# A change to a kernel

A Trainium2 kernel in Tile for eight cores. Each change is traced through the code before it is run; then its result is given, and at the end why.

## The inputs

From the reference program:

~~~python
kernel_name = 'mk_prb_d1_jaxref_r2_9d93a5'
~~~

The reference program's inputs, by name, type and shape, before any split over the cores:

~~~text
L0_attn_x: bfloat16 [2, 4096, 512]
L0_attn_A_ssm: bfloat16 [512, 16]
L0_attn_B_ssm: bfloat16 [512, 16]
L0_attn_C_ssm: bfloat16 [512, 16]
L0_attn_D_ssm: bfloat16 [512]
L0_attn_scale1: bfloat16 [512]
L0_attn_scale2: bfloat16 [512]
L0_attn_w1: bfloat16 [512, 2048]
L0_attn_b1: bfloat16 [2048]
L0_attn_w2: bfloat16 [2048, 512]
L0_attn_b2: bfloat16 [512]
L0_ffn_w_gate: bfloat16 [1408, 512]
L0_ffn_w_up: bfloat16 [1408, 512]
L0_ffn_w_down: bfloat16 [512, 1408]
~~~

## The kernel

This version passes the check below. Lines that stand in the diff are not repeated here, as marked.

~~~python
# ... lines 1 to 3 stand in the diff
from concourse.libnrt import (
    PhysicalAddress,
    get_dma_mask_from_physical,
    logical_to_physical_core_id,
)
BF = mybir.dt.bfloat16
F32 = mybir.dt.float32
U16 = mybir.dt.uint16
ALU = mybir.AluOpType
AF = mybir.ActivationFunctionType
AX = mybir.AxisListType.X
ET = mybir.EngineType
ALL = [list(range(8))]
def input_shard_spec():
    all8 = ("core_a", "core_b", "hbm")
    return {
        "L0_attn_x": ("core_a", ("core_b", "hbm"), None),
        "L0_attn_A_ssm": (all8, None),
        "L0_attn_B_ssm": (all8, None),
        "L0_attn_C_ssm": (all8, None),
        "L0_attn_D_ssm": (all8,),
        "L0_attn_scale1": (all8,),
        "L0_ffn_w_gate": ("core_a", ("core_b", "hbm")),
        "L0_ffn_w_up": ("core_a", ("core_b", "hbm")),
        "L0_ffn_w_down": (all8, None),
    }
def _consts():
    eye = np.eye(128, dtype=np.float32)
    mats = np.zeros((128, 128 + 128 + 8 + 512), np.float32)
    mats[:, 0:128] = eye
    mats[:, 128:256] = eye[::-1]
    for p in range(128):
# ... lines 36 to 50 stand in the diff
    ins = {k: full(v) for k, v in ins.items()}
    outs = [full(o) for o in outs]
    V, S, G, PE = nc.vector, nc.scalar, nc.gpsimd, nc.tensor
    x_d = ins["L0_attn_x"][0]
    out = outs[0].rearrange("b s d -> (b s) d")
    mats_np, f_np = _consts()
    mats_d = nc.inline_tensor(mats_np)
    f_d = nc.inline_tensor(f_np)
    kr_d = nc.dram_tensor("kr_d", [256, 64], BF)
    land = nc.dram_tensor("land_d", [8, 8, 128, 512], BF)
    from contextlib import ExitStack
# ... lines 62 to 355 stand in the diff
                phys = lambda k: logical_to_physical_core_id(arm.logical - rank + k, node, trn_type="TRN2")
                if rank:
                    root = phys(0)
                    pa = PhysicalAddress.from_phys(root)
                    cc.remote_dma(land[c, rank], o[:], remote_sem=cc.sems[c], pid=pa.pnc, routing_id=pa.rid, dma_engine_mask=get_dma_mask_from_physical(arm.pa.phys, root))
                else:
                    if c == 0:
                        cc.wait_entry_barrier(synchronizes=[land[:]])
                    tot = sum(bin(get_dma_mask_from_physical(phys(k), arm.pa.phys)).count("1") for k in range(1, 8))
                    cc.wait_inc(cc.sems[c], tot, acquire=[land[c]])
# ... lines 366 to 388 stand in the diff
~~~

## The check

Each version is built for the chip and then run in the instruction-level simulator with its race detector on. The run must end, and the outputs must be finite and agree with the reference within bounds. A version can fail by a data race, a semaphore race, a deadlock, NaN or inf, wrong values, a read of memory that it has not written, or a refusal by the build. The simulator fills memory that was never written with NaN and refuses most reads of bytes that still belong to an earlier tile. Tile gives a tile its slot at its first write; tiles of one tag take their slots in the order in which the code first writes them, while other ready work may be reordered; a deadlock over slots is found when the kernel is built.

## Change 1, to the kernel above

~~~diff
--- before.py
+++ after.py
@@ -1,3 +1,4 @@
+import ml_dtypes
 import numpy as np
 import concourse.bass as bass
 from concourse import mybir
@@ -36,15 +37,20 @@
         mats[p, 256 + p // 16] = 1.0
         for m in range(8):
             mats[p, 264 + m * 64:264 + (m + 1) * 64] = 1.0 if m == p // 16 else 0.0
-    f = np.zeros((128, 8 + 128 + 129 + 128), np.float32)
+    f = np.zeros((128, 20 + 128 + 129 + 128), np.float32)
     f[:, 0] = -np.arange(128)
-    f[:, 1] = 1e-5
-    f[:, 2] = 1e-6
+    f[:, 2:4] = -1.0 / 512
+    f[:, 4:6] = 1.0 / 512
+    f[:, 6:8] = 1e-5
+    f[:, 8:10] = 1e-6
+    f[:, 10:14] = -0.5
+    f[:, 14] = -1.0
+    f[:, 15] = 1.0
     dt = np.exp(np.linspace(np.log(0.001), np.log(0.1), 16)).astype(np.float32)
-    f[:, 8:136] = np.tile(dt, 8)[None]
-    f[:, 136:265] = -np.arange(129, dtype=np.float32)[None]
-    f[:, 265:393] = eye
-    return mats, f
+    f[:, 20:148] = np.tile(dt, 8)[None]
+    f[:, 148:277] = -np.arange(129, dtype=np.float32)[None]
+    f[:, 277:405] = eye
+    return mats.astype(ml_dtypes.bfloat16), f
 def kernel(tc, ins, outs):
     nc = tc.nc
     full = lambda t: t[tuple(slice(None) for _ in t.shape)]
@@ -62,294 +68,331 @@
     with ExitStack() as es:
         P = es.enter_context(tc.sbuf_pool(name="main", bufs=1))
         ps = es.enter_context(tc.psum_pool(name="ps", bufs=1))
+        es.enter_context(tc.manual_schedule(engines={ET.PE, ET.DVE, ET.Activation, ET.Pool, ET.SP}))
         def psum(tag, shape, dt=F32):
             bufs = {"gu": 4, "tp": 2, "mm": 2}[tag]
             return ps.tile(shape, dt, tag=tag, name=tag, bufs=bufs)
-        def T(shape, dt=BF, name=None, pool=None, **kw):
-            return (pool or P).tile(shape, dt, name=name, **kw)
-        wraw = T([88, 2, 8, 128], name="wraw")
-        nc.sync.dma_start(out=wraw[:, 0], in_=ins["L0_ffn_w_gate"].rearrange("(p n) h -> p n h", n=8))
-        nc.scalar.dma_start(out=wraw[:, 1], in_=ins["L0_ffn_w_up"].rearrange("(p n) h -> p n h", n=8))
+        def T(shape, dt=BF, name=None, tag=None, bufs=1):
+            return P.tile(shape, dt, name=name, tag=tag or name, bufs=bufs)
+        TT, TS = V.tensor_tensor, V.tensor_scalar
+        GT = G.tensor_tensor
+        act = S.activation
+        wraw = T([88, 2, 2, 4, 128], name="wraw", tag="w1")
+        for a, k in enumerate(("w_gate", "w_up")):
+            (nc.sync, nc.scalar)[a].dma_start(out=wraw[:, :, a], in_=ins[f"L0_ffn_{k}"].rearrange("(u p n) h -> p u n h", u=2, n=4))
         xs = T([128, 8, 512], name="xs")
         xv = x_d.rearrange("(c p) d -> p c d", p=128)
-        nc.sync.dma_start(out=xs[:, 0:4], in_=xv[:, 0:4])
-        nc.scalar.dma_start(out=xs[:, 4:8], in_=xv[:, 4:8])
+        cm = T([128, mats_np.shape[1]], name="cm")
         cf = T([128, f_np.shape[1]], F32, name="cf")
-        nc.sync.dma_start(out=cf[:], in_=f_d[:, :])
-        cm = T([128, mats_np.shape[1]], name="cm")
-        nc.gpsimd.dma_start(out=cm[:], in_=mats_d[:, :])
+        nc.sync.dma_start(out=xs[:, 0:2], in_=xv[:, 0:2])
+        nc.scalar.dma_start(out=cf[:], in_=f_d[:, :])
+        nc.scalar.dma_start(out=cm[:], in_=mats_d[:, :])
+        nc.sync.dma_start(out=xs[:, 2:4], in_=xv[:, 2:4])
+        nc.sync.dma_start(out=xs[:, 4:8], in_=xv[:, 4:8])
         ident, flip, mask8 = cm[:, 0:128], cm[:, 128:256], cm[:, 256:264]
         maskx = cm[:, 264:776]
-        negj, epsln, epsrms = cf[:, 0:1], cf[:, 1:2], cf[:, 2:3]
-        dtr = cf[:, 8:136]
-        iota, idf = cf[:, 136:265], cf[:, 265:393]
+        negj = cf[:, 0:1]
+        cneg, c512, ceps, ceps6, chalf = (cf[:, 2 * i:2 * i + 2] for i in range(1, 6))
+        cm1, c1 = cf[:, 14:15], cf[:, 15:16]
+        dtr = cf[:, 20:148]
+        iota, idf = cf[:, 148:277], cf[:, 277:405]
         abc = T([8, 3, 128], name="abc")
         for i, k in enumerate("ABC"):
-            nc.sync.dma_start(out=abc[:, i], in_=ins[f"L0_attn_{k}_ssm"].rearrange("(g m) n -> g (m n)", m=8))
+            G.dma_start(out=abc[:, i], in_=ins[f"L0_attn_{k}_ssm"].rearrange("(g m) n -> g (m n)", m=8))
         s1g = T([8, 8], name="s1g")
-        nc.sync.dma_start(out=s1g[:], in_=ins["L0_attn_scale1"].rearrange("(g m) -> g m", m=8))
+        G.dma_start(out=s1g[:], in_=ins["L0_attn_scale1"].rearrange("(g m) -> g m", m=8))
         ds = T([1, 2, 64], name="ds")
-        nc.sync.dma_start(out=ds[:, 0], in_=ins["L0_attn_D_ssm"].unsqueeze(0))
-        nc.sync.dma_start(out=ds[:, 1], in_=ins["L0_attn_scale1"].unsqueeze(0))
-        vec20 = T([20, 128], name="vec20")
-        nc.sync.dma_start(out=vec20[0:16, :], in_=ins["L0_attn_b1"].rearrange("(f p) -> f p", p=128))
-        nc.sync.dma_start(out=vec20[16:20, :], in_=ins["L0_attn_scale2"].rearrange("(f p) -> f p", p=128))
-        b2b = T([128, 512], name="b2b")
-        nc.sync.dma_start(out=b2b[:], in_=ins["L0_attn_b2"].unsqueeze(0).broadcast_to([128, 512]))
-        wdraw = T([64, 1408], name="wdraw")
-        nc.sync.dma_start(out=wdraw[:], in_=ins["L0_ffn_w_down"])
-        nhalf = T([128, 8], F32, name="nhalf")
-        G.memset(nhalf[:], -0.5)
-        def scales(amax, np_, n, tag, pool, bufs=1):
-            s = pool.tile([128, n], BF, name=f"s_{tag}", bufs=bufs)
-            r32 = pool.tile([128, n], F32, name=f"r32_{tag}", bufs=bufs)
-            r = pool.tile([128, n], BF, name=f"r_{tag}", bufs=bufs)
-            V.tensor_scalar(s[0:np_], amax, 1.0 / 6.0, 1e-12, op0=ALU.mult, op1=ALU.max)
-            V.reciprocal(r32[0:np_], s[0:np_])
-            V.tensor_copy(r[0:np_], r32[0:np_])
+        G.dma_start(out=ds[:, 0], in_=ins["L0_attn_D_ssm"].unsqueeze(0))
+        G.dma_start(out=ds[:, 1], in_=ins["L0_attn_scale1"].unsqueeze(0))
+        abrd = T([128, 1024], name="abrd", tag="sc0", bufs=2)
+        G.dma_start(out=abrd[:], in_=ins["L0_attn_A_ssm"].rearrange("d n -> (d n)").unsqueeze(0).broadcast_to([128, 1024]))
+        wgu_t = T([128, 2, 8, 704], name="wgu", tag="wgu")
+        wgu = [wgu_t[:, u] for u in range(2)]
+        xnp = T([128, 8, 4, 16, 8], name="xnp")
+        xqT = T([128, 4, 1024], name="xqT")
+        us = T([128, 8, 8, 64], name="us", tag="us")
+        ur = T([128, 8, 512], name="ur", tag="ur")
+        vp = T([128, 8, 8, 128], name="vp", tag="big1")
+        G.memset(vp[:].rearrange("p a b c -> p (a b c)").bitcast(mybir.dt.uint32), 0)
+        D0 = T([128, 8, 2, 32], F32, name="D0", tag="hT7")
+        kr = T([128, 2, 64], name="kr")
+        si = T([128, 8, 2, 32], name="si")
+        G.memset(kr[:, 1], 0.0)
+        G.memset(D0[:], 0.0)
+        G.memset(si[:], 0.0)
+        def scales(amax, np_, n, tag, bufs=1):
+            s = T([128, n], name=f"s_{tag}", bufs=bufs)
+            r = T([128, n], name=f"r_{tag}", bufs=bufs)
+            TS(s[0:np_], amax, 1.0 / 6.0, 1e-12, op0=ALU.mult, op1=ALU.max)
+            with nc.allow_low_precision("block scale reciprocal"):
+                V.reciprocal(r[0:np_], s[0:np_])
             return s, r
-        def round4(xr, m, np_):
-            V.tensor_scalar(m.bitcast(U16), xr.bitcast(U16), 0x7FFF, None, op0=ALU.bitwise_and)
-            V.tensor_scalar(m, m, 64.0, 96.0, op0=ALU.mult, op1=ALU.max)
-            V.tensor_tensor(xr, xr, m, op=ALU.add)
-            V.tensor_tensor(xr, xr, m, op=ALU.subtract)
-        wgu = [T([128, 8, 704], name=f"wgu{u}") for u in range(2)]
-        wd = T([128, 8, 704], name="wd")
-        yr = T([128, 8, 512], name="yr")
-        xn = T([128, 8, 512], name="xn")
-        xqT = T([128, 4, 1024], name="xqT")
-        with tc.sbuf_pool(name="early", bufs=1) as E:
-            wam = T([88, 2, 64], F32, name="wam", pool=E)
-            V.tensor_reduce(wam[:].rearrange("p a b -> p (a b)"), wraw[:].rearrange("p a n (b j) -> p (a n b) j", j=16), axis=AX, op=ALU.max, apply_absolute_value=True)
-            ws, wr = scales(wam[:].rearrange("p a b -> p (a b)"), 88, 128, "w", E)
-            wx = T([88, 2048], name="wx", pool=E)
-            wm = T([88, 2048], name="wm", pool=E)
-            wq = T([88, 2, 8, 128], name="wq", pool=E)
-            V.tensor_tensor(wx[:].rearrange("p (b j) -> p b j", j=16), wraw[:].rearrange("p a n (b j) -> p (a n b) j", j=16), wr[0:88].unsqueeze(2).broadcast_to([88, 128, 16]), op=ALU.mult)
-            round4(wx[:], wm[:], 88)
-            V.tensor_tensor(wq[:].rearrange("p a n (j b) -> p (a n) b j", b=8), wx[:].rearrange("p (a b j) -> p a b j", b=8, j=16), ws[0:88].rearrange("p (a b) -> p a b", b=8).unsqueeze(3).broadcast_to([88, 16, 8, 16]), op=ALU.mult)
-            wT = T([128, 2, 2, 16, 22], name="wT", pool=E)
+        def round4(xr, m):
+            TS(m.bitcast(U16), xr.bitcast(U16), 0x7FFF, None, op0=ALU.bitwise_and)
+            TS(m, m, 64.0, 96.0, op0=ALU.mult, op1=ALU.max)
+            TT(xr, xr, m, op=ALU.add)
+            TT(xr, xr, m, op=ALU.subtract)
+        def gather(dst, src):
+            with tc.collective(replica_groups=ALL, shared_outs=[dst], sems=1) as cc:
+                inc = cc.remote_dma_broadcast_einops(dst, src, remote_sem=cc.sems[0], repeat="R p f -> S p R f")
+                cc.wait_inc(cc.sems[0], inc, acquire=[dst])
+        def exchange(dst, src):
+            with tc.collective(replica_groups=ALL, shared_outs=[dst], sems=1) as cc:
+                inc = cc.remote_dma_broadcast_einops(dst, src, remote_sem=cc.sems[0], rearrange="R p S f -> S p R f")
+                cc.wait_inc(cc.sems[0], inc, acquire=[dst])
+        def w_quant(u):
+            raw = wraw[:, u].rearrange("p a n (b j) -> p (a n b) j", j=16)
+            wam = T([88, 64], F32, name="wam", bufs=2)
+            V.tensor_reduce(wam[:], raw, axis=AX, op=ALU.max, apply_absolute_value=True)
+            s, r = scales(wam[:], 88, 64, "w", 2)
+            wx = T([88, 1024], name="wx", tag="sc0", bufs=2)
+            wm = T([88, 1024], name="wm", tag="sc1", bufs=2)
+            wq = T([88, 1024], name="wq", tag="sc2", bufs=2)
+            TT(wx[:].rearrange("p (b j) -> p b j", j=16), raw, r[0:88].unsqueeze(2).broadcast_to([88, 64, 16]), op=ALU.mult)
+            round4(wx[:], wm[:])
+            TT(wq[:].rearrange("p (c j b) -> p c b j", b=8, j=16), wx[:].rearrange("p (c b j) -> p c b j", b=8, j=16), s[0:88].rearrange("p (c b) -> p c b", b=8).unsqueeze(3).broadcast_to([88, 8, 8, 16]), op=ALU.mult)
+            return wq
+        def w_send(u, wq):
+            wT = T([128, 2, 16, 22], name="wT", tag=("hT3", "hT2")[u])
+            tp = psum("tp", [128, 2, 4, 88], BF)
             for a in range(2):
-                tp = psum("tp", [128, 8, 88], BF)
-                for n in range(8):
-                    PE.transpose(tp[:, n], wq[:, a, n, :], ident[0:88, 0:88])
-                for u in range(2):
-                    S.copy(wT[:, u, a].rearrange("p (jj n) b -> p jj n b", jj=2), tp[:, :, u * 44:(u + 1) * 44].rearrange("p n (b jj) -> p jj n b", jj=2))
-            for u in range(2):
-                with tc.collective(replica_groups=ALL, shared_outs=[wgu[u][:]], sems=1) as cc:
-                    inc = cc.remote_dma_broadcast_einops(wgu[u][:], wT[:, u].rearrange("p a j b -> p (a j b)"), remote_sem=cc.sems[0], repeat="R p f -> S p R f")
-                    cc.wait_inc(cc.sems[0], inc, acquire=[wgu[u][:]])
-            mv = T([128, 8, 2], F32, name="mv", pool=E)
-            st = T([128, 8, 6], F32, name="st", pool=E)
-            rstd = T([128, 8], F32, name="rstd", pool=E)
-            ru = T([128, 8], F32, name="ru", pool=E)
-            tmp8 = T([128, 8], F32, name="tmp8", pool=E)
-            us = T([128, 8, 8, 64], name="us", pool=E)
-            for h in range(2):
-                hs = slice(4 * h, 4 * h + 4)
-                for c in range(4 * h, 4 * h + 4):
-                    V.bn_stats(st[:, c], xs[:, c])
-                    V.bn_aggr(mv[:, c], st[:, c])
-                var = mv[:, hs, 1]
-                V.tensor_scalar(rstd[:, hs], var, 1e-5, None, op0=ALU.add)
-                G.tensor_tensor(rstd[:, hs], rstd[:, hs], nhalf[:, 0:4], op=ALU.pow)
-                V.tensor_tensor(tmp8[:, hs], rstd[:, hs], rstd[:, hs], op=ALU.mult)
-                V.tensor_tensor(tmp8[:, hs], tmp8[:, hs], var, op=ALU.mult)
-                V.tensor_scalar(tmp8[:, hs], tmp8[:, hs], 1e-6, None, op0=ALU.add)
-                G.tensor_tensor(ru[:, hs], tmp8[:, hs], nhalf[:, 0:4], op=ALU.pow)
-                V.tensor_tensor(ru[:, hs], ru[:, hs], rstd[:, hs], op=ALU.mult)
-                for c in range(4 * h, 4 * h + 4):
-                    un = E.tile([128, 512], BF, name="un", bufs=2)
-                    V.tensor_scalar(un[:], xs[:, c], mv[:, c, 0:1], ru[:, c:c + 1], op0=ALU.subtract, op1=ALU.mult)
-                    fp = psum("mm", [128, 512])
-                    PE.matmul(fp[:], flip, un[:], start=True, stop=True)
-                    S.copy(us[:, :, c, :], fp[:].rearrange("p (s m) -> p s m", s=8))
-                    V.tensor_scalar(xn[:, c], xs[:, c], mv[:, c, 0:1], rstd[:, c:c + 1], op0=ALU.subtract, op1=ALU.mult)
-            ur = T([128, 8, 512], name="ur", pool=E)
-            with tc.collective(replica_groups=ALL, shared_outs=[ur[:]], sems=1) as cc:
-                inc = cc.remote_dma_broadcast_einops(ur[:], us[:].rearrange("p s c m -> p s (c m)"), remote_sem=cc.sems[0], rearrange="R p S f -> S p R f")
-                cc.wait_inc(cc.sems[0], inc, acquire=[ur[:]])
-            ea = T([8, 128], F32, name="ea", pool=E)
-            ac = T([8, 2, 128], F32, name="ac", pool=E)
-            om = T([8, 128], F32, name="om", pool=E)
-            rea = T([8, 128], F32, name="rea", pool=E)
-            S.activation(ea[:], abc[:, 0], AF.Exp)
-            V.tensor_tensor(ac[:, 0], ea[:], dtr[0:8], op=ALU.mult)
-            S.activation(om[:], ac[:, 0], AF.Exp, scale=-1.0)
-            V.tensor_scalar(om[:], om[:], -1.0, 1.0, op0=ALU.mult, op1=ALU.add)
-            V.reciprocal(rea[:], ea[:])
-            V.tensor_tensor(om[:], om[:], rea[:], op=ALU.mult)
-            V.tensor_tensor(om[:], om[:], abc[:, 1], op=ALU.mult)
-            V.tensor_tensor(om[:], om[:], abc[:, 2], op=ALU.mult)
-            V.tensor_tensor(ac[:, 1].rearrange("g (m n) -> g m n", n=16), om[:].rearrange("g (m n) -> g m n", n=16), s1g[:].unsqueeze(2).broadcast_to([8, 8, 16]), op=ALU.mult)
-            arow_p = psum("tp", [128, 2, 8])
+                for n in range(4):
+                    PE.transpose(tp[:, a, n], wq[:, (a * 4 + n) * 128:(a * 4 + n + 1) * 128], ident[0:88, 0:88])
+            for a in range(2):
+                S.copy(wT[:, a].rearrange("p (pp n) b -> p n pp b", n=4), tp[:, a].rearrange("p n (b pp) -> p n pp b", pp=4))
+            gather(wgu[u], wT[:].rearrange("p a j b -> p (a j b)"))
+        sx = T([128, 8], F32, name="sx")
+        nm = T([128, 8], F32, name="nm")
+        vs = T([128, 8], F32, name="vs")
+        rstd = T([128, 8], F32, name="rstd")
+        kk = T([128, 8], F32, name="kk")
+        nb = T([128, 8], F32, name="nb")
+        def ln_sum(g):
+            for c in (2 * g, 2 * g + 1):
+                junk = T([128, 512], name="junk", bufs=2)
+                act(junk[:], xs[:, c], AF.Identity, accum_out=sx[:, c:c + 1])
+            q = slice(2 * g, 2 * g + 2)
+            GT(nm[:, q], sx[:, q], cneg, op=ALU.mult)
+        def ln_sq(g):
+            for c in (2 * g, 2 * g + 1):
+                junk = T([128, 512], name="junk", bufs=2)
+                act(junk[:], xs[:, c], AF.Square, bias=nm[:, c:c + 1], accum_out=vs[:, c:c + 1])
+            q = slice(2 * g, 2 * g + 2)
+            GT(vs[:, q], vs[:, q], c512, op=ALU.mult)
+            GT(rstd[:, q], vs[:, q], ceps, op=ALU.add)
+            GT(rstd[:, q], rstd[:, q], chalf, op=ALU.pow)
+            GT(nb[:, q], nm[:, q], rstd[:, q], op=ALU.mult)
+        fks = {}
+        def ln_k(g):
+            q = slice(2 * g, 2 * g + 2)
+            GT(kk[:, q], rstd[:, q], rstd[:, q], op=ALU.mult)
+            GT(kk[:, q], kk[:, q], vs[:, q], op=ALU.mult)
+            GT(kk[:, q], kk[:, q], ceps6, op=ALU.add)
+            GT(kk[:, q], kk[:, q], chalf, op=ALU.pow)
+            for c in (2 * g, 2 * g + 1):
+                fks[c] = T([128, 128], name="fk", bufs=4)
+                GT(fks[c][:], flip, kk[:, c:c + 1].broadcast_to([128, 128]), op=ALU.mult)
+        def ln_xn(g):
+            for c in (2 * g, 2 * g + 1):
+                act(xnp[:, c].rearrange("p k j b -> p k b j"), xs[:, c].rearrange("p (k b j) -> p k b j", b=8, j=16), AF.Identity, bias=nb[:, c:c + 1], scale=rstd[:, c:c + 1])
+        xn_nat = lambda c: xnp[:, c].rearrange("p k j b -> p k b j")
+        def flips(g):
+            for c in (2 * g, 2 * g + 1):
+                fp = psum("mm", [128, 512])
+                PE.matmul(fp[:], fks[c][:], xnp[:, c].rearrange("p k j b -> p (k j b)"), start=True, stop=True)
+                S.copy(us[:, :, c, :].rearrange("p (k s) (b j) -> p k s b j", s=2, j=16), fp[:].rearrange("p (k j s b) -> p k s b j", k=4, j=16, s=2))
+        def x_quant(g):
+            cs = slice(2 * g, 2 * g + 2)
+            xam = T([128, 64], F32, name="xam", bufs=2)
+            V.tensor_reduce(xam[:].rearrange("p (k b) -> p k b", b=8), xnp[:, cs].rearrange("p c k j b -> p (c k) b j"), axis=AX, op=ALU.max, apply_absolute_value=True)
+            s, r = scales(xam[:], 128, 64, "x", 2)
+            xr = T([128, 1024], name="xr", tag="sc0", bufs=2)
+            xm = T([128, 1024], name="xm", tag="sc1", bufs=2)
+            xrv = xr[:].rearrange("p (k j b) -> p k j b", j=16, b=8)
+            bc = lambda t: t[:].rearrange("p (k b) -> p k b", b=8).unsqueeze(2).broadcast_to([128, 8, 16, 8])
+            TT(xrv, xnp[:, cs].rearrange("p c k j b -> p (c k) j b"), bc(r), op=ALU.mult)
+            round4(xr[:], xm[:])
+            TT(xrv, xrv, bc(s), op=ALU.mult)
+            return xr
+        def x_tr(g, xr):
+            tp = psum("tp", [128, 2, 4, 128], BF)
+            for i in range(8):
+                PE.transpose(tp[:, i // 4, i % 4], xr[:, i * 128:(i + 1) * 128], ident)
+            S.copy(xqT[:, :, g * 256:(g + 1) * 256].rearrange("p k (c t) -> p c k t", c=2), tp[:])
+        ea = T([8, 128], F32, name="ea")
+        ac = T([8, 2, 128], F32, name="ac")
+        om = T([8, 128], F32, name="om")
+        rea = T([8, 128], F32, name="rea")
+        arow = T([128, 2, 8], F32, name="arow")
+        dA128 = T([128, 8], F32, name="dA128")
+        mc = T([128, 8, 8], name="mc")
+        dsum = T([1, 64], name="dsum")
+        ek = T([128, 8, 130], name="ek", tag="hT5")
+        abx = T([128, 1024], F32, name="abx", tag="yr")
+        toep = T([128, 128, 64], name="toep", tag="big0")
+        def par_a():
+            act(ea[:], abc[:, 0], AF.Exp)
+            GT(ac[:, 0], ea[:], dtr[0:8], op=ALU.mult)
+            act(om[:], ac[:, 0], AF.Exp, scale=-1.0)
+            act(abx[:], abrd[:], AF.Exp)
+            GT(rea[:], ea[:], cm1[0:8].broadcast_to([8, 128]), op=ALU.pow)
+            GT(om[:], c1[0:8].broadcast_to([8, 128]), om[:], op=ALU.subtract)
+            GT(om[:], om[:], rea[:], op=ALU.mult)
+            GT(om[:], om[:], abc[:, 1], op=ALU.mult)
+            GT(om[:], om[:], abc[:, 2], op=ALU.mult)
+            GT(ac[:, 1].rearrange("g (m n) -> g m n", n=16), om[:].rearrange("g (m n) -> g m n", n=16), s1g[:].unsqueeze(2).broadcast_to([8, 8, 16]), op=ALU.mult)
+            GT(dsum[:], ds[:, 0], ds[:, 1], op=ALU.mult)
+        def par_b():
+            arow_p = psum("mm", [128, 2, 8])
             for i in range(2):
                 PE.transpose(arow_p[:, i], ac[:, i], idf[0:8, 0:8])
-            arow = T([128, 2, 8], F32, name="arow", pool=E)
-            V.tensor_copy(arow[:], arow_p[:])
-            dA128 = T([128, 8], F32, name="dA128", pool=E)
-            S.activation(dA128[:], arow[:, 0], AF.Exp, scale=-128.0)
-            D0 = T([128, 8, 2, 32], F32, name="D0", pool=E)
-            G.memset(D0[:], 0.0)
-            G.tensor_copy(D0[:, :, :, 1:32], dA128[:].unsqueeze(2).unsqueeze(3).broadcast_to([128, 8, 2, 31]))
-            mc = T([128, 8, 8], name="mc", pool=E)
-            V.tensor_tensor(mc[:], mask8.unsqueeze(1).broadcast_to([128, 8, 8]), arow[:, 1].unsqueeze(2).broadcast_to([128, 8, 8]), op=ALU.mult)
-            dsum = T([1, 64], name="dsum", pool=E)
-            V.tensor_tensor(dsum[:], ds[:, 0], ds[:, 1], op=ALU.mult)
-            ek = T([128, 8, 130], name="ek", pool=E)
+            S.copy(arow[:], arow_p[:])
+            act(dA128[:], arow[:, 0], AF.Exp, scale=-128.0)
+            GT(mc[:], mask8.unsqueeze(1).broadcast_to([128, 8, 8]), arow[:, 1].unsqueeze(2).broadcast_to([128, 8, 8]), op=ALU.mult)
             for g in range(8):
-                S.activation(ek[:, g, 0:129], iota, AF.Exp, scale=arow[:, 0, g:g + 1])
-            kp = psum("tp", [128, 64])
+                act(ek[:, g, 0:129], iota, AF.Exp, scale=arow[:, 0, g:g + 1])
+            kp = psum("mm", [128, 64])
             for g in range(8):
                 PE.matmul(kp[:, 8 * g:8 * g + 8], ek[:, g, 0:128], mc[:, g], start=(g == 0), stop=False)
                 PE.matmul(kp[:, 8 * g:8 * g + 8], ident[0:1, :], dsum[:, 8 * g:8 * g + 8], start=False, stop=(g == 7))
-            kr = T([128, 2, 64], name="kr", pool=E)
-            G.memset(kr[:, 1], 0.0)
-            V.tensor_copy(kr[:, 0], kp[:])
+            S.copy(kr[:, 0], kp[:])
             nc.sync.dma_start(out=kr_d[0:127, :], in_=kr[0:127, 1])
             nc.sync.dma_start(out=kr_d[127:255, :], in_=kr[:, 0])
-            toep = T([128, 128, 64], name="toep", pool=E)
             nc.sync.dma_start(out=toep[:].rearrange("p i m -> p (i m)"), in_=bass.AP(kr_d[:, :].tensor, 0, [[64, 128], [1, 8192]]))
-            abrd = T([128, 1024], name="abrd", pool=E)
-            a_flat = ins["L0_attn_A_ssm"].rearrange("d n -> (d n)")
-            nc.scalar.dma_start(out=abrd[:], in_=a_flat.unsqueeze(0).broadcast_to([128, 1024]))
-            abx = T([128, 1024], F32, name="abx", pool=E)
-            S.activation(abx[:], abrd[:], AF.Exp)
-            V.tensor_tensor(abx[:].rearrange("p (g q) -> p g q", q=128), abx[:].rearrange("p (g q) -> p g q", q=128), dtr.unsqueeze(1).broadcast_to([128, 8, 128]), op=ALU.mult)
-            vp = T([128, 8, 8, 128], name="vp", pool=E)
-            G.memset(vp[:].rearrange("p a b c -> p (a b c)").bitcast(mybir.dt.uint32), 0)
+        def par_c():
+            av = abx[:].rearrange("p (g q) -> p g q", q=128)
+            GT(av, av, dtr.unsqueeze(1).broadcast_to([128, 8, 128]), op=ALU.mult)
             vpa = vp[:]
             vdiag = bass.AP(vpa.tensor, vpa.offset, [list(vpa.ap[0]), [1024, 8], [144, 8], [1, 16]])
-            S.activation(vdiag, abx[:].rearrange("p (g m n) -> p g m n", m=8, n=16), AF.Exp, scale=negj)
-            ucols = ur[:].rearrange("p r (c m) -> p m (r c)", m=64)
+            act(vdiag, abx[:].rearrange("p (g m n) -> p g m n", m=8, n=16), AF.Exp, scale=negj)
+            G.tensor_copy(D0[:, :, :, 1:32], dA128[:].unsqueeze(2).unsqueeze(3).broadcast_to([128, 8, 2, 31]))
+        ucols = ur[:].rearrange("p r (c m) -> p m (r c)", m=64)
+        so = T([128, 512], F32, name="so", tag="hT6")
+        sm = T([128, 8, 8, 64], name="sm", tag="wd")
+        def states():
             zp = psum("mm", [128, 8, 64])
             for g in range(8):
                 for m in range(8):
                     PE.matmul(zp[:, g], vp[:, g, m], ucols[:, 8 * g + m], start=(g == 0 and m == 0), stop=(g == 7 and m == 7))
-            so = T([128, 512], F32, name="so", pool=E)
             V.tensor_tensor_scan(so[:], D0[:].rearrange("p a b c -> p (a b c)"), zp[:].rearrange("p a b -> p (a b)"), 0.0, op0=ALU.mult, op1=ALU.add)
-            si = T([128, 8, 2, 32], name="si", pool=E)
-            G.memset(si[:], 0.0)
             sov = so[:].rearrange("p (g b c) -> p g b c", g=8, b=2)
             for b in range(2):
-                V.tensor_tensor(si[:, :, b, 1:32], sov[:, :, b, 0:31], arow[:, 1].unsqueeze(2).broadcast_to([128, 8, 31]), op=ALU.mult)
-            sm = T([128, 8, 8, 64], name="sm", pool=E)
-            ys = T([128, 8, 8, 64], name="ys", pool=E)
+                TT(si[:, :, b, 1:32], sov[:, :, b, 0:31], arow[:, 1].unsqueeze(2).broadcast_to([128, 8, 31]), op=ALU.mult)
+            for g in range(8):
+                TT(sm[:, g], si[:, g].rearrange("p b c -> p (b c)").unsqueeze(1).broadcast_to([128, 8, 64]), maskx.rearrange("p (m c) -> p m c", m=8), op=ALU.mult)
+        def apply(ys, gs):
             ysv = ys[:].rearrange("p s c m -> p m (s c)")
-            for g in range(8):
-                V.tensor_tensor(sm[:, g], si[:, g].rearrange("p b c -> p (b c)").unsqueeze(1).broadcast_to([128, 8, 64]), maskx.rearrange("p (m c) -> p m c", m=8), op=ALU.mult)
-                yp = psum("gu", [128, 8, 64])
+            for g in gs:
+                yp = psum("mm", [128, 8, 64])
                 for m in range(8):
                     PE.matmul(yp[:, m], toep[:, :, 8 * g + m], ucols[:, 8 * g + m], start=(m == 0), stop=False)
                 PE.matmul(yp[:].rearrange("p m c -> p (m c)"), ek[:, g, 1:129], sm[:, g].rearrange("p m c -> p (m c)"), start=False, stop=True)
                 S.copy(ysv[:, 8 * g:8 * g + 8], yp[:])
-            with tc.collective(replica_groups=ALL, shared_outs=[yr[:]], sems=1) as cc:
-                inc = cc.remote_dma_broadcast_einops(yr[:], ys[:].rearrange("p s c m -> p s (c m)"), remote_sem=cc.sems[0], rearrange="R p S f -> S p R f")
-                cc.wait_inc(cc.sems[0], inc, acquire=[yr[:]])
-            xam = T([128, 8, 32], F32, name="xam", pool=E)
-            for c2 in range(4):
-                cs = slice(2 * c2, 2 * c2 + 2)
-                V.tensor_reduce(xam[:, cs].rearrange("p c b -> p (c b)"), xn[:, cs].rearrange("p c (b j) -> p (c b) j", j=16), axis=AX, op=ALU.max, apply_absolute_value=True)
-                s, r = scales(xam[:, cs].rearrange("p c b -> p (c b)"), 128, 64, "x", E, bufs=2)
-                xr = E.tile([128, 1024], BF, name="xr", bufs=2)
-                xm = E.tile([128, 1024], BF, name="xm", bufs=2)
-                xrv = xr[:].rearrange("p (k j b) -> p k j b", j=16, b=8)
-                V.tensor_tensor(xrv, xn[:, cs].rearrange("p c (k b j) -> p (c k) j b", b=8, j=16), r[:].rearrange("p (k b) -> p k b", b=8).unsqueeze(2).broadcast_to([128, 8, 16, 8]), op=ALU.mult)
-                round4(xr[:], xm[:], 128)
-                V.tensor_tensor(xrv, xrv, s[:].rearrange("p (k b) -> p k b", b=8).unsqueeze(2).broadcast_to([128, 8, 16, 8]), op=ALU.mult)
-                tp = psum("tp", [128, 2, 4, 128], BF)
-                for i in range(8):
-                    PE.transpose(tp[:, i // 4, i % 4], xr[:, i * 128:(i + 1) * 128], ident)
-                S.copy(xqT[:, :, c2 * 256:(c2 + 1) * 256].rearrange("p k (c t) -> p c k t", c=2), tp[:])
-            dam = T([64, 88], F32, name="dam", pool=E)
-            V.tensor_reduce(dam[:], wdraw[:].rearrange("p (b j) -> p b j", j=16), axis=AX, op=ALU.max, apply_absolute_value=True)
-            s, r = scales(dam[:], 64, 88, "d", E)
-            dx = T([64, 1408], name="dx", pool=E)
-            dm = T([64, 1408], name="dm", pool=E)
-            dq = T([64, 1408], name="dq", pool=E)
-            V.tensor_tensor(dx[:].rearrange("p (b j) -> p b j", j=16), wdraw[:].rearrange("p (b j) -> p b j", j=16), r[0:64].unsqueeze(2).broadcast_to([64, 88, 16]), op=ALU.mult)
-            round4(dx[:], dm[:], 64)
-            V.tensor_tensor(dq[:].rearrange("p (h j b) -> p h b j", h=4, j=16), dx[:].rearrange("p (h b j) -> p h b j", h=4, j=16), s[0:64].rearrange("p (h b) -> p h b", h=4).unsqueeze(3).broadcast_to([64, 4, 22, 16]), op=ALU.mult)
-            wdT = T([128, 11, 64], name="wdT", pool=E)
+        def wd_quant():
+            dq = []
+            for h in range(2):
+                raw = wdraw[:, h * 704:(h + 1) * 704].rearrange("p (b j) -> p b j", j=16)
+                dam = T([64, 44], F32, name="dam", bufs=2)
+                V.tensor_reduce(dam[:], raw, axis=AX, op=ALU.max, apply_absolute_value=True)
+                s, r = scales(dam[:], 64, 44, "d", 2)
+                dx = T([64, 704], name="dx", tag="sc0", bufs=2)
+                dm = T([64, 704], name="dm", tag="sc1", bufs=2)
+                dh = T([64, 704], name="dq", tag="sc2", bufs=2)
+                TT(dx[:].rearrange("p (b j) -> p b j", j=16), raw, r[0:64].unsqueeze(2).broadcast_to([64, 44, 16]), op=ALU.mult)
+                round4(dx[:], dm[:])
+                TT(dh[:].rearrange("p (h j b) -> p h b j", h=2, j=16), dx[:].rearrange("p (h b j) -> p h b j", h=2, j=16), s[0:64].rearrange("p (h b) -> p h b", h=2).unsqueeze(3).broadcast_to([64, 2, 22, 16]), op=ALU.mult)
+                dq.append(dh)
+            return dq
+        def wd_send(dq):
+            wdT = T([128, 11, 64], name="wdT")
             tp = psum("tp", [128, 11, 64], BF)
             for i in range(11):
-                PE.transpose(tp[:, i], dq[:, i * 128:(i + 1) * 128], ident[0:64, 0:64])
+                if i == 5:
+                    PE.transpose(tp[0:64, 5], dq[0][:, 640:704], ident[0:64, 0:64])
+                    PE.transpose(tp[64:128, 5], dq[1][:, 0:64], ident[0:64, 0:64])
+                elif i < 5:
+                    PE.transpose(tp[:, i], dq[0][:, i * 128:(i + 1) * 128], ident[0:64, 0:64])
+                else:
+                    PE.transpose(tp[:, i], dq[1][:, i * 128 - 704:i * 128 - 576], ident[0:64, 0:64])
             S.copy(wdT[:], tp[:])
-            with tc.collective(replica_groups=ALL, shared_outs=[wd[:]], sems=1) as cc:
-                inc = cc.remote_dma_broadcast_einops(wd[:], wdT[:].rearrange("p a b -> p (a b)"), remote_sem=cc.sems[0], repeat="R p f -> S p R f")
-                cc.wait_inc(cc.sems[0], inc, acquire=[wd[:]])
-        L = es.enter_context(tc.sbuf_pool(name="late", bufs=1, reuse_waits="tile"))
-        w1 = T([128, 4, 2048], name="w1", pool=L)
-        nc.sync.dma_start(out=w1[:], in_=ins["L0_attn_w1"].rearrange("(k p) f -> p k f", p=128))
-        w2 = T([128, 16, 512], name="w2", pool=L)
-        nc.sync.dma_start(out=w2[:], in_=ins["L0_attn_w2"].rearrange("(f p) d -> p f d", p=128))
-        vp20 = psum("tp", [128, 20], BF)
-        PE.transpose(vp20[:], vec20[:], ident[0:20, 0:20])
-        bs = T([128, 20], F32, name="bs", pool=L)
-        V.tensor_copy(bs[:], vp20[:])
-        h2T = T([128, 4, 1024], name="h2T", pool=L)
-        res = T([128, 8, 512], name="res", pool=L)
-        ss = T([128, 8], F32, name="ss", pool=L)
-        r2 = T([128, 8], F32, name="r2", pool=L)
-        hT = T([128, 8, 11, 128], name="hT", pool=L)
-        gT = T([128, 2, 16, 512], name="gT", pool=L)
+            gather(wd[:], wdT[:].rearrange("p a b -> p (a b)"))
+        hs, hTs = {}, {}
         def gate_up(c):
-            h = L.tile([128, 1408], BF, name="h", bufs=3)
+            h = hs[c] = T([128, 1408], name="h", bufs=5)
             for q in range(4):
-                half, u = q // 2, q % 2
+                half, u = q % 2, q // 2
                 gp = psum("gu", [128, 352])
                 up = psum("gu", [128, 352])
                 for a, pt in enumerate((gp, up)):
                     for k in range(4):
                         PE.matmul(pt[:], xqT[:, k, c * 128:(c + 1) * 128], wgu[u][:, half * 4 + k, a * 352:(a + 1) * 352], start=(k == 0), stop=(k == 3))
-                sg = L.tile([128, 352], BF, name="sg", bufs=4)
-                S.activation(sg[:], gp[:], AF.Silu)
-                V.tensor_tensor(h[:, q * 352:(q + 1) * 352], sg[:], up[:], op=ALU.mult)
-            return h
-        def quant_h(c, h):
-            hm = L.tile([128, 1408], BF, name="hm", bufs=2)
-            am = L.tile([128, 88], F32, name="am", bufs=2)
+                sg = T([128, 352], name="sg", bufs=4)
+                act(sg[:], gp[:], AF.Silu)
+                ub = T([128, 352], name="ub", bufs=4)
+                S.copy(ub[:], up[:])
+                qq = half * 2 + u
+                TT(h[:, qq * 352:(qq + 1) * 352], sg[:], ub[:], op=ALU.mult)
+        def h_quant(c):
+            h = hs[c]
+            hm = T([128, 1408], name="hm", tag="sc1", bufs=2)
+            am = T([128, 88], F32, name="am", bufs=2)
             V.tensor_reduce(am[:], h[:].rearrange("p (q j b) -> p q b j", q=4, j=16), axis=AX, op=ALU.max, apply_absolute_value=True)
-            s, r = scales(am[:], 128, 88, "h", L, bufs=2)
+            s, r = scales(am[:], 128, 88, "h", bufs=2)
             hv = h[:].rearrange("p (q j b) -> p q j b", q=4, j=16)
             bc = lambda t: t[:].rearrange("p (q b) -> p q b", q=4).unsqueeze(2).broadcast_to([128, 4, 16, 22])
-            V.tensor_tensor(hv, hv, bc(r), op=ALU.mult)
-            round4(h[:], hm[:], 128)
-            G.tensor_tensor(hv, hv, bc(s), op=ALU.mult)
+            TT(hv, hv, bc(r), op=ALU.mult)
+            round4(h[:], hm[:])
+            GT(hv, hv, bc(s), op=ALU.mult)
+        def h_tr(c):
+            h = hs[c]
+            hT = hTs[c] = T([128, 11, 128], name=f"hT{c}")
             for lo, n in ((0, 6), (6, 5)):
                 tp = psum("tp", [128, n, 128], BF)
                 for i in range(n):
                     PE.transpose(tp[:, i], h[:, (lo + i) * 128:(lo + i + 1) * 128], ident)
-                S.copy(hT[:, c, lo:lo + n], tp[:])
-        def a_norm(c):
-            x1 = L.tile([128, 512], BF, name="x1", bufs=2)
-            V.tensor_tensor(x1[:].rearrange("p (r m) -> p r m", m=64), xn[:, c].rearrange("p (r m) -> p r m", m=64), yr[:].rearrange("p r (c m) -> p c r m", m=64)[:, c], op=ALU.add)
-            sq = L.tile([128, 512], BF, name="sq", bufs=2)
-            S.activation(sq[:], x1[:], AF.Square, accum_out=ss[:, c:c + 1])
-            V.tensor_scalar(r2[:, c:c + 1], ss[:, c:c + 1], 1.0 / 512, 1e-6, op0=ALU.mult, op1=ALU.add)
-            G.tensor_tensor(r2[:, c:c + 1], r2[:, c:c + 1], nhalf[:, 0:1], op=ALU.pow)
-            G.tensor_tensor(res[:, c], xs[:, c], b2b[:], op=ALU.add)
-            G.tensor_tensor(res[:, c], res[:, c], x1[:], op=ALU.add)
-            h2 = L.tile([128, 512], BF, name="h2", bufs=2)
-            V.tensor_scalar(h2[:], x1[:], r2[:, c:c + 1], None, op0=ALU.mult)
-            tp = psum("tp", [128, 4, 128], BF)
+                S.copy(hT[:, lo:lo + n], tp[:])
+        ss = T([128, 8], F32, name="ss")
+        r2 = T([128, 8], F32, name="r2")
+        def a_norm(hf):
+            x1s, h2s = [], []
+            cs = range(4 * hf, 4 * hf + 4)
+            for c in cs:
+                x1 = T([128, 512], name="x1", bufs=4)
+                x1s.append(x1)
+                TT(x1[:].rearrange("p (k r b j) -> p k r b j", k=4, r=2, j=16), xnp[:, c].rearrange("p k j (r b) -> p k r b j", r=2), yr[:].rearrange("p (k r) (c b j) -> p c k r b j", r=2, c=8, j=16)[:, c], op=ALU.add)
+                junk = T([128, 512], name="junk", bufs=2)
+                act(junk[:], x1[:], AF.Square, accum_out=ss[:, c:c + 1])
+            sl = slice(4 * hf, 4 * hf + 4)
+            GT(r2[:, sl], ss[:, sl], cf[:, 4:5].broadcast_to([128, 4]), op=ALU.mult)
+            GT(r2[:, sl], r2[:, sl], cf[:, 8:9].broadcast_to([128, 4]), op=ALU.add)
+            GT(r2[:, sl], r2[:, sl], cf[:, 10:14], op=ALU.pow)
+            for c, x1 in zip(cs, x1s):
+                h2 = T([128, 512], name="h2", tag=("sc0", "sc2")[c % 2], bufs=2)
+                h2s.append(h2)
+                TS(h2[:], x1[:], r2[:, c:c + 1], None, op0=ALU.mult)
             for k in range(4):
-                PE.transpose(tp[:, k], h2[:, k * 128:(k + 1) * 128], ident)
-            V.tensor_copy(h2T[:, :, c * 128:(c + 1) * 128], tp[:])
-        def mm1(hf):
-            for f in range(16):
+                tp = psum("tp", [128, 4, 128], BF)
+                for i in range(4):
+                    PE.transpose(tp[:, i], h2s[i][:, k * 128:(k + 1) * 128], ident)
+                act(h2T[:, k, hf * 512:(hf + 1) * 512], tp[:].rearrange("p i t -> p (i t)"), AF.Copy, scale=bs[:, 16 + k:17 + k])
+            for c, x1 in zip(cs, x1s):
+                GT(res[:, c], xs[:, c], b2b[:], op=ALU.add)
+                GT(res[:, c], res[:, c], x1[:], op=ALU.add)
+        gTs = {}
+        def mm1(hf, fs):
+            for f in fs:
                 pt = psum("mm", [128, 512])
                 for k in range(4):
                     PE.matmul(pt[:], w1[:, k, f * 128:(f + 1) * 128], h2T[:, k, hf * 512:(hf + 1) * 512], start=(k == 0), stop=(k == 3))
-                S.activation(gT[:, hf, f], pt[:], AF.Gelu, bias=bs[:, f:f + 1])
+                act(gTs[hf][:, f], pt[:], AF.Gelu, bias=bs[:, f:f + 1])
         def outp(c, cc):
             pt = psum("mm", [128, 512])
             for f in range(16):
-                PE.matmul(pt[:], gT[:, c // 4, f, (c % 4) * 128:(c % 4 + 1) * 128], w2[:, f], start=(f == 0), stop=False)
+                PE.matmul(pt[:], gTs[c // 4][:, f, (c % 4) * 128:(c % 4 + 1) * 128], w2[:, f], start=(f == 0), stop=False)
             for i in range(11):
-                PE.matmul(pt[:], hT[:, c, i], wd[:].rearrange("p r (i m) -> p i r m", m=64)[:, i], start=False, stop=(i == 10))
-            o = L.tile([128, 512], BF, name="o", bufs=3)
-            V.tensor_tensor(o[:], pt[:], res[:, c], op=ALU.add)
+                PE.matmul(pt[:], hTs[c][:, i], wd[:].rearrange("p r (i m) -> p i r m", m=64)[:, i], start=False, stop=(i == 10))
+            o = T([128, 512], name="o", tag="x1", bufs=4)
+            TT(o[:], pt[:], res[:, c], op=ALU.add)
             for arm in tc.SwitchCoreId([ET.Pool, ET.SP], n=128):
                 rank = arm.logical % 8
                 node = arm.node_id_4 & 1
@@ -366,23 +409,102 @@
                     nc.sync.dma_start(out=out[c * 128:(c + 1) * 128, :], in_=o[:])
                     ov = out.rearrange("(r c q p) d -> c q r (p d)", r=8, c=8, q=16)[c]
                     nc.sync.dma_start(out=ov[:, 1:8], in_=land[c, 1:8].rearrange("r (q p) d -> q r (p d)", q=16))
-        for k in range(4):
-            V.tensor_scalar(w1[:, k], w1[:, k], bs[:, 16 + k:17 + k], None, op0=ALU.mult)
-        hs = {}
-        for c in range(4):
-            hs[c] = gate_up(c)
-            quant_h(c, hs[c])
-        for c in range(4):
-            a_norm(c)
-        mm1(0)
-        for c in range(4, 8):
-            hs[c] = gate_up(c)
-            quant_h(c, hs[c])
-        for c in range(4, 8):
-            a_norm(c)
+        ln_sum(0)
+        ln_sum(1)
+        ln_sq(0)
+        wq0 = w_quant(0)
+        ln_sq(1)
+        w_send(0, wq0)
+        ln_xn(0)
+        par_a()
+        wq1 = w_quant(1)
+        ln_k(0)
+        ln_sum(2)
+        ln_sum(3)
+        w_send(1, wq1)
+        flips(0)
+        ln_k(1)
+        ln_xn(1)
+        par_b()
+        par_c()
+        xr = x_quant(0)
+        x_tr(0, xr)
+        ln_sq(2)
+        ln_sq(3)
+        flips(1)
+        vec20 = T([20, 128], name="vec20")
+        nc.sync.dma_start(out=vec20[0:16, :], in_=ins["L0_attn_b1"].rearrange("(f p) -> f p", p=128))
+        nc.sync.dma_start(out=vec20[16:20, :], in_=ins["L0_attn_scale2"].rearrange("(f p) -> f p", p=128))
+        b2b = T([128, 512], name="b2b")
+        nc.sync.dma_start(out=b2b[:], in_=ins["L0_attn_b2"].unsqueeze(0).broadcast_to([128, 512]))
+        wdraw = T([64, 1408], name="wdraw", tag="hT4")
+        nc.sync.dma_start(out=wdraw[:], in_=ins["L0_ffn_w_down"])
+        w1 = T([128, 4, 2048], name="w1")
+        nc.sync.dma_start(out=w1[:], in_=ins["L0_attn_w1"].rearrange("(k p) f -> p k f", p=128))
+        bs = T([128, 20], F32, name="bs")
+        gate_up(0)
+        ln_k(2)
+        ln_xn(2)
+        flips(2)
+        xr = x_quant(1)
+        x_tr(1, xr)
+        gate_up(1)
+        ln_k(3)
+        ln_xn(3)
+        flips(3)
+        exchange(ur[:], us[:].rearrange("p s c m -> p s (c m)"))
+        xr = x_quant(2)
+        gate_up(2)
+        x_tr(2, xr)
+        xr = x_quant(3)
+        gate_up(3)
+        x_tr(3, xr)
+        states()
+        gate_up(4)
+        ys = T([128, 8, 8, 64], name="ys", tag="us")
+        apply(ys, range(8))
+        yr = T([128, 8, 512], name="yr")
+        exchange(yr[:], ys[:].rearrange("p s c m -> p s (c m)"))
+        vp20 = psum("tp", [128, 20], BF)
+        PE.transpose(vp20[:], vec20[:], ident[0:20, 0:20])
+        S.copy(bs[:], vp20[:])
+        dq = wd_quant()
+        gate_up(5)
+        wd = T([128, 8, 704], name="wd")
+        wd_send(dq)
+        h_quant(0)
+        gate_up(6)
+        h_tr(0)
+        h_quant(1)
+        gate_up(7)
+        h_tr(1)
+        h2T = T([128, 4, 1024], name="h2T", tag="ur")
+        res = xs
+        w2 = T([128, 16, 512], name="w2", tag="wgu")
+        nc.sync.dma_start(out=w2[:], in_=ins["L0_attn_w2"].rearrange("(f p) d -> p f d", p=128))
+        gTs[0] = T([128, 16, 512], name="gT0", tag="big0")
+        gTs[1] = T([128, 16, 512], name="gT1", tag="big1")
+        a_norm(0)
+        mm1(0, range(8))
+        h_quant(2)
+        a_norm(1)
+        mm1(0, range(8, 16))
+        h_tr(2)
+        h_quant(3)
+        mm1(1, range(0, 4))
+        h_tr(3)
+        h_quant(4)
+        mm1(1, range(4, 8))
+        h_tr(4)
+        h_quant(5)
+        mm1(1, range(8, 16))
+        h_tr(5)
+        h_quant(6)
+        h_quant(7)
         with tc.collective(replica_groups=ALL, shared_outs=[land[:]], sems=8) as cc:
-            for c in range(4):
+            outp(0, cc)
+            h_tr(6)
+            outp(1, cc)
+            h_tr(7)
+            for c in range(2, 8):
                 outp(c, cc)
-            mm1(1)
-            for c in range(4, 8):
-                outp(c, cc)
~~~

### Trace

1. Diff by hunk.
 - Constants: `f` widens to 405 columns. `mats` becomes bf16, and `cm` is loaded from it.
 - Scheduling: `tc.manual_schedule(engines={ET.PE, ET.DVE, ET.Activation, ET.Pool, ET.SP})` is entered, and one pool `main` replaces `early` and `late`.
 - Tags: `w1` (wraw, then w1), `big0` (toep, gT0), `big1` (vp, gT1), `wgu` (wgu, w2), `us` (us, ys), `ur` (ur, h2T), `yr` (abx, yr), `wd` (sm, wd), `hT2`..`hT7` (wT, wdraw, ek, so, D0, then hT), `sc0`..`sc2`, `x1` (x1, o).
 - Layer norm moves to Scalar sums and GpSimd arithmetic. The flip matmul takes a scaled `fk`.
 - `gate_up` copies `up` into `ub`; `h` has `bufs=5`. `a_norm` works on half batches, and `res = xs`.
 - The tail becomes a hand-written order of calls.

2. Constant columns. `cneg, c512, ceps, ceps6, chalf` are `cf[:, 2*i:2*i+2]` for i = 1..5: columns 2-3 = -1/512, 4-5 = 1/512, 6-7 = 1e-5, 8-9 = 1e-6, 10-11 = -0.5. `f[:, 10:14] = -0.5` also serves `cf[:, 10:14]`. `dtr` is 20:148, `iota` 148:277, `idf` 277:405. These agree with the fills.

3. Layer norm algebra. `nm = -sum/512`. `Square` with bias `nm` accumulates the squared deviations, and times 1/512 that is the variance. `rstd = (var+1e-5)^-0.5`, `nb = nm*rstd`, and xn = `xs*rstd + nb`. `kk = (rstd²·var+1e-6)^-0.5`. The flip matmul multiplies row p of `flip` by kk[p], with p the contraction partition, so row p of xn is scaled. That equals the former `ru = kk*rstd` applied to the centred x.

4. PSUM. Tags `gu` 4, `tp` 2 and `mm` 2 make 8 banks. The largest are `tp` [128,2,4,128] bf16 = 2048 bytes and `zp` [128,8,64] fp32 = 2048 bytes. All fit. GpSimd operands are `nm`, `kk`, `fk`, `res`, `h` and similar, all SBUF, so the Trainium skill's ban on GpSimd touching PSUM is met.

5. Does the single pool fit? Bytes per partition:
 - w1 16384, xs 8192, cm 1552, cf 1620, abc 768, s1g about 32, ds 256: 28804.
 - sc0 2×2048, sc1 2×2816 (hm), sc2 2×2048: 42628.
 - wgu 22528; xnp, xqT, us and ur 32768; big0 and big1 32768: 130692.
 - Eight hT tags ×2816 = 22528: 153220. kr 256, si 1024: 154500.
 - Scales for w, x, d, h 2080; wam, xam, dam, am 2080: 158660.
 - Six statistics 192, junk 2048, fk 1024, ea/ac/om/rea 2560, arow 64, dA128 32, mc 128, dsum 128: 164836.
 - yr 8192, wd 11264, wdT 1408, h 5×2816 = 14080, sg 2816, ub 2816: 205412.
 - x1 4096, vec20 256, b2b 1024, bs 80, ss and r2 64: 210932.
 The Trainium skill gives about 208 KiB usable = 212992. About 2 KB remains before small padding, less than one more `h` slot.

6. Early tag rotation. `sc0`: abrd takes slot 0 and wx0 slot 1. wx1 needs one of the two released: wx0's reads end in `w_quant(0)`, and abrd's only reader, `act(abx[:], abrd[:], AF.Exp)` in `par_a`, precedes `w_quant(1)`. xr0 follows wx0's reads. xr2 and xr3 alternate with `x_tr(2)` placed before `x_quant(3)`. `sc2`: wq0, wq1, dq0, dq1, then h2 for c = 1, 3 and for c = 5, 7; each earlier pair has its transposes issued before the reuse. No cycle arises here.

7. Single-slot tags. hT3 and hT2 hold wT and are read by the gathers at the start. wdraw (hT4) is read in `wd_quant`, before `h_tr(4)`. ek (hT5), so (hT6) and D0 (hT7) end in `apply` or `states`. `wd` takes over sm after `apply`. `ur` to h2T: ucols' last read is in `apply`, before `a_norm(0)`. `wgu` to w2 is issued after `gate_up(7)`. Each previous tenant's last access stands earlier in the code.

8. `fk` has 4 slots. `ln_k(2)` takes the slots of fk0 and fk1, which `flips(0)` read earlier, and `ln_k(3)` those of `flips(1)`. `x1` has 4 slots: `a_norm(0)` reads its four to the end before `a_norm(1)` writes. Both close on the call order.

9. `h` has 5 slots: `h = hs[c] = T([128, 1408], name="h", bufs=5)`. Order of the tail: `gate_up(0)`, (1), (2), (3), `states()`, `gate_up(4)`, `apply`, `wd_quant()`, `gate_up(5)`, `wd_send(dq)`, `h_quant(0)`, `gate_up(6)`, `h_tr(0)`.
 First writes: h0..h4 fill slots 0..4. In `gate_up(5)`, q = 0, `TT(h[:, qq * 352:(qq + 1) * 352], sg[:], ub[:], op=ALU.mult)` is the sixth first write. Are there only five earlier tiles, and is any released?

10. No h tile has been released by then. h0 is still to be read and rewritten by `h_quant(0)`: `V.tensor_reduce(am[:], h[:]...)`, `TT(hv, hv, bc(r))`, `round4`, the GpSimd multiply. Finally `h_tr(0)` reads it with `PE.transpose(tp[:, i], h[:, ...], ident)`. All of these stand after `gate_up(5)`, and h1..h4 are used later still. So h5 needs slot 0, and slot 0 needs `h_tr(0)`.

11. Could another order rescue it? If Vector work could be reordered, `h_quant(0)` might run ahead of h5's write. But DVE is in the `manual_schedule` set, as are PE, Activation and Pool, which by its name keeps each listed engine in code order. On DVE, `TT` into h5 stands before the `tensor_reduce` of h0. On PE, after `gate_up(5)`'s and `wd_send`'s work come `gate_up(6)`'s matmuls, then `h_tr(0)`. The cycle is: h5's write waits for h0's release; that waits for `h_tr(0)`; that waits for `h_quant(0)`; and that stands behind h5's write on DVE. The later order is also tight: `gate_up(6)` would need h1, freed only by `h_tr(1)` after `gate_up(7)`.

12. Remaining places. The output section gives `o` the `x1` tag with 4 slots, whose old x1 reads come before. `res = xs` overwrites xs[:, c] only after the layer norm reads. `wdT` halves join at i = 5: dq[0] columns 640..703 fill rows 0..63 and dq[1] columns 0..63 fill rows 64..127, which is index 640..767. No earlier fault appears.

13. Weighing. The slot cycle at `gate_up(5)` does not depend on timing: six tiles are live in five slots, with every release behind the blocked write on the same in-order engine. Such a cycle is found when the build allocates slots. What remains uncertain is how strictly the manual schedule binds DVE. The forecast is a deadlock at the first write of the sixth `h`.

Verdict before the run: it deadlocks (chance of passing: 6 in 100).

### Result

The version deadlocked.

~~~text
concourse.bass_interp.DeadlockException: Deadlock detected!
Tile w2_1268 (needed by I-1269, InstDMACopy from kernel.py::484) is waiting for a slot of tag 'wgu' of pool 'main' (bufs=1); all of that tag's slots are held by wgu_126.
Tile h_1006 (needed by I-1021, InstTensorTensor from kernel.py::334) is waiting for a slot of tag 'h' (without tag= or offset=, a tile's tag is its name) of pool 'main' (bufs=5); all of that tag's slots are held by h_390, h_491, h_586, h_671, h_818.
Tile sg_1111 (needed by I-1112, InstActivation from kernel.py::330) is waiting for a slot of tag 'sg' (without tag= or offset=, a tile's tag is its name) of pool 'main' (bufs=4); all of that tag's slots are held by sg_1017, sg_1032, sg_1047, sg_1062.
Tile gu_1131 (needed by I-1133, InstMatmult from kernel.py::328) is waiting for a slot of tag 'gu' (without tag= or offset=, a tile's tag is its name) of pool 'ps' (bufs=4); all of that tag's slots are held by gu_1101, gu_1102, gu_1116, gu_1117.
If the tiles on a line above must be live at the same time, raise bufs= for their tag or give some of them another tag.
Core 0, ins I-1036, InstTensorTensor from kernel.py::334 deadlocked waiting for instruction I-1021, InstTensorTensor from kernel.py::334 to start in instruction I-1036
Core 0, ins I-1051, InstTensorTensor from kernel.py::334 deadlocked waiting for instruction I-1036, InstTensorTensor from kernel.py::334 to start in instruction I-1051
Core 0, ins I-1089, InstTensorReduce from kernel.py::339 deadlocked waiting for instruction I-1066, InstTensorTensor from kernel.py::334 to start in instruction I-1089
Core 0, ins I-1092, InstTensorScalarPtr from kernel.py::126 deadlocked waiting for instruction I-1089, InstTensorReduce from kernel.py::339 to complete in instruction I-1092
Core 0, ins I-1093, InstReciprocal from kernel.py::128 deadlocked waiting for instruction I-1092, InstTensorScalarPtr from kernel.py::126 to complete in instruction I-1093
[cut]
~~~

## Trying a fix

Steps 9 to 11 found it: `h_1006`, needed by I-1021, is the sixth `h`; `h_390`, `h_491`, `h_586`, `h_671`, `h_818` hold its five slots. I-1089 is `h_quant(0)`'s reduce, stuck behind. `gate_up(6)` and `gate_up(7)` likewise need `h_tr(1)` and `h_tr(2)` first; the list is cut.

~~~diff
--- before.py
+++ after.py
@@ -470,13 +470,15 @@
         S.copy(bs[:], vp20[:])
         dq = wd_quant()
+        h_quant(0)
+        h_tr(0)
         gate_up(5)
         wd = T([128, 8, 704], name="wd")
         wd_send(dq)
-        h_quant(0)
+        h_quant(1)
+        h_tr(1)
         gate_up(6)
-        h_tr(0)
-        h_quant(1)
+        h_quant(2)
+        h_tr(2)
         gate_up(7)
-        h_tr(1)
         h2T = T([128, 4, 1024], name="h2T", tag="ur")
         res = xs
@@ -487,8 +489,6 @@
         a_norm(0)
         mm1(0, range(8))
-        h_quant(2)
         a_norm(1)
         mm1(0, range(8, 16))
-        h_tr(2)
         h_quant(3)
         mm1(1, range(0, 4))
~~~

Tiles 0, 1 and 2 are now transposed before tiles 5, 6 and 7 are first written, so at most five `h` are live. No space is added. `hT2` held only an early `wT`, and the `sc1` and `tp` tenants still end before their successors. `w2` follows `gate_up(7)` as before. The remaining risk is a race, a wrong value or a chip-build refusal elsewhere in this large change that the deadlock hid. Chance of passing: 77 in 100.

The patched version passed the check.

The run confirms that the new call order breaks the slot cycle and that the check finds no second fault; the patched version was not run on a chip. It cures the fault for the check, with `bufs=5`, the tags and the manual schedule kept. It changes the queue order: on PE, `gate_up(5)`, `gate_up(6)` and `gate_up(7)` now stand behind `h_tr(0)`, `h_tr(1)` and `h_tr(2)` in turn. Whether each transpose call had to move was not tested alone.

## Why change 1 failed

A tile takes its slot at its first write, and a slot comes free only after the old tile's last use. On engines kept in code order, that use, and the work it waits for, must not be queued behind whatever waits for the slot. Here the last use of `h_390` is in `h_tr(0)`, which needs `h_quant(0)`, and the reduce of `h_quant(0)` stands on DVE behind the first write of the sixth `h` in `gate_up(5)`. That a tile takes its slot at its first write is from the check's description; the message bears out the held slots and the order on DVE. Before the change, each `gate_up(c)` was followed at once by `quant_h(c, hs[c])`, transposes included, so three slots were enough.

On a chip. The build stops while the instructions are being ordered, so no program exists and nothing reaches a chip.

The trace in hindsight. The forecast was right, and steps 9 to 11 decided it. Step 11 took the fixed order of DVE from the name `manual_schedule`, a guess that the message bears out. Step 13 puts every release behind the write on the same engine, which is not exact: the last reads of an `h` are PE transposes, held back because they need DVE work that stands behind the write. Step 11 also names the next tight place, `gate_up(6)`; `gate_up(7)` is another, and the patched version mends both. The total of step 5 recounts to 210932, which leaves about 1,900 bytes of about 212,800, while a sixth `h` slot costs 2816. A repair by order alone needs no such room, and that is what the patched version does.

To carry over. When a kernel is put under a manual schedule with a tag of few slots, count the tiles that are live at each first write. Where they outnumber the slots, check that neither the last use of the old tile nor any work which that use needs is queued, on any engine, behind the write that needs the slot or behind work that waits for that write.
